# A change to a kernel

A Trainium2 kernel in raw Bass. Each change is traced through the code before it is run; then its result is given, and at the end why.

## The inputs

From the reference program:

~~~python
kernel_name = 'mk_xattn_ffn_d1_seqx_r2_30a2c4'
~~~

The reference program's inputs, by name, type and shape:

~~~text
x: float32 [4, 1024, 512]
ctx_1024: float32 [4, 64, 512]
mask_Bx1xSxS2_ik0: int32 [4, 1, 1024, 64]
mask_Bx1xS2_bk0: bool [4, 1, 64]
L0_xattn_Wq: float32 [1024, 512]
L0_xattn_Wk: float32 [1024, 512]
L0_xattn_Wv: float32 [1024, 512]
L0_xattn_Wo: float32 [512, 1024]
L0_xattn_bo: float32 [512]
L0_ffn_gate_w: float32 [2, 512]
L0_ffn_w1: float32 [2, 512, 2048]
L0_ffn_b1: float32 [2, 2048]
L0_ffn_w2: float32 [2, 2048, 512]
L0_ffn_b2: float32 [2, 512]
L0_ffn_sw1: float32 [512, 2048]
L0_ffn_sb1: float32 [2048]
L0_ffn_sw2: float32 [2048, 512]
L0_ffn_sb2: float32 [512]
~~~

## The kernel

This version passes the check below. Parts that the changes do not touch are left out, as marked.

~~~python
from contextlib import ExitStack
import numpy as np
import concourse.bass as bass
from concourse import mybir
F32 = mybir.dt.float32
F16 = mybir.dt.float16
I32 = mybir.dt.int32
U8 = mybir.dt.uint8
ALU = mybir.AluOpType
ACT = mybir.ActivationFunctionType
AX = mybir.AxisListType
RMAX = bass.bass_isa.ReduceOp.max
P = 128
BATCH, SEQ, DM = 4, 1024, 512
KEYS, HEADS, DH = 64, 16, 64
INNER = HEADS * DH
HID = 2048
ROWS = BATCH * SEQ
KC = DM // P
PAIRS = HEADS // 2
HC = HID // P
HK = HEADS * KEYS
SUB = ROWS // P
TOK = 256
TILES = ROWS // TOK
SLOTS = ROWS + P
SLOT_SUBS = SLOTS // P
SLOT_TILES = TILES + 1
HALF = TILES
SCALE = DH ** -0.5
NEG = float(3.4028234663852886e38)
EPS = 1e-5
LN_SCALE = 2.0 ** 11
P_SCALE = 2.0 ** 15
TIE = 2.0 ** -25
# ... lines 36 to 41 left out
def at_least(eng, sem, value):
    if not isinstance(value, int) or value > 0:
        eng.wait_ge(sem, value)
def wait_apart(eng, sem, count):
    if isinstance(count, int):
        at_least(eng, sem, count)
    else:
        count = eng.to_reg(count)
        eng.wait_ge(sem, 1)
        eng.wait_ge(sem, count)
# ... lines 52 to 61 left out
def carve(room):
    word = [0]
    def take(shape, dt=F32):
        words = int(np.prod(shape)) * mybir.dt.size(dt) // 4
        v = room[:, word[0]:word[0] + words]
        word[0] += words
        assert word[0] <= room.shape[1]
        if dt != F32:
            v = v.bitcast(dt)
        if len(shape) == 1:
            return v
        d = "abcd"[:len(shape)]
        return v.rearrange(f"p ({' '.join(d)}) -> p {' '.join(d)}", **dict(zip(d, shape)))
# ... lines 75 to 81 stand in the diff
    e1_d = nc.dram_tensor("e1_split", (2, 2, DM, HID), F16, kind="Internal").ap()
    e2_d = nc.dram_tensor("e2_split", (2, 2, HID, DM), F16, kind="Internal").ap()
# ... lines 84 to 87 left out
    with ExitStack() as ctx:
        def sem(name):
            return ctx.enter_context(nc.semaphore(name))
        def sb(name, shape, dt=F32, where=ctx):
            return where.enter_context(nc.sbuf_tensor(name, shape, dt))
        def ps(name, shape, where):
            return where.enter_context(nc.psum_tensor(name, shape, F32))
        ident = sb("ident", [P, P])
        sc = sb("sc", [P, 48])
        expert1 = sb("expert1", [P, SUB])
# ... lines 98 to 129 left out
        rows_room = sb("rows_room", [P, 4, DM])
        room_a = sb("room_a", [P, 8192])
        banks_a = ctx.enter_context(nc.psum_tensor("banks_a", [P, HK], F32))
        wA = weight_set(room_f)
        wB = weight_set(room_v)
        first_in = {n: sem("s_" + n) for n in ("w1_in0", "w2_in0")}
        snet = Net("s", TILES, sem, sc, ident, A1, A2, room_a, rows_room, banks_a)
        enet = Net("e", SLOT_TILES, sem, sc, ident, EA1, EA2, room_a, rows_room, banks_a, half=HALF)
        stored = {(n, u): sem(f"a_{n}{u}") for n in ("x1_out", "z_out") for u in range(2)}
        with ExitStack() as at:
# ... lines 140 to 147 left out
            with ExitStack() as a:
# ... lines 149 to 166 left out
                KV = BATCH * KEYS
# ... lines 168 to 170 left out
                def sems(*names):
                    for n in names:
                        S[n] = a.enter_context(nc.semaphore("a_" + n))
# ... lines 174 to 179 left out
                for n in ("r_in", "sw_in", "sw_out"):
                    for u in range(2):
                        S[n, u] = a.enter_context(nc.semaphore(f"a_{n}{u}"))
# ... lines 183 to 189 stand in the diff
                swh = take([2, DM], F16)
                swl = take([2, DM], F16)
                xn = take([2, DM])
                xTh = take([2, KC, P], F16)
# ... lines 194 to 204 left out
                take = carve(room_b)
                s = take([2, HEADS, KEYS])
                mx = take([2, HEADS])
                sm = take([2, HEADS])
                ri = take([2, HEADS])
                pTh = take([PAIRS, P], F16)
# ... lines 211 to 217 stand in the diff
                mv = sb("mv", [P, 2, 2], F32, a)
                ve = sb("ve", [P, 2, 1], F32, a)
                rs = sb("rs", [P, 2, 1], F32, a)
                st2 = sb("st2", [P, 2, 6], F32, a)
                mv2 = sb("mv2", [P, 2, 2], F32, a)
                ve2 = sb("ve2", [P, 2, 1], F32, a)
                rs2 = sb("rs2", [P, 2, 1], F32, a)
                minus = sb("minus", [P, 1], F32, a)
                mm1 = sb("mm1", [P, 2, 1], F32, a)
                mm2 = sb("mm2", [P, 2, 1], F32, a)
                shift1 = sb("shift1", [P, 2, 1], F32, a)
                shift2 = sb("shift2", [P, 2, 1], F32, a)
                gg = sb("gg", [P, 2, 1], F32, a)
# ... lines 231 to 243 left out
                def count(g, u):
                    return N * g + u + 1
# ... lines 246 to 249 left out
                def step(eng, g, u, d, fn):
                    g2, u2 = shift(g, u, d, N)
                    if live(g2, u2, N, SUB):
                        fn(eng, g2, u2)
                def rows(t, g, u):
                    return t[bass.ds((N * g + u) * P, P), :]
                def last_tile(g, u):
                    return isinstance(g, int) and N * g + u == SUB - 1
                def first_tile(g, u, d):
                    return isinstance(g, int) and N * g + u + d == 0
                with nc.Block() as block:
                    @block.sync
                    def _(sp):
# ... lines 263 to 295 left out
                        def load_w(e, g, u):
                            wait_apart(e, S["swl"], count(g, u) - 2)
                            e.dma_start(sw[:, u % 2, :], sw_rows((sw1, sw2)[u % 2], g, u)).then_inc(S["sw_in", u % 2], 16)
                        def sw_rows(t, g, u):
                            return units(t)[bass.ds((2 * g + u // 2) * P, P), :]
                        def store_w(e, g, u):
                            wait_apart(e, S["swl"], count(g, u))
# ... lines 303 to 313 stand in the diff
                                    step(sp, g, u, 6, load_x)
                                step(sp, g, u, 4, load_m)
# ... lines 316 to 334 stand in the diff
                    @block.tensor
                    def _(pe):
                        def t_x(e, g, u):
                            e.wait_ge(S["xn"], count(g, u))
                            at_least(e, S["xTh"], count(g, u) - 1)
                            for k in range(KC):
                                mm = e.transpose(pX[:, k * P:(k + 1) * P], xn[:, u % 2, k * P:(k + 1) * P], ident[:, :])
                            mm.then_inc(S["xT"], 1)
                        def sim(e, g, u):
# ... lines 344 to 362 left out
                        def attend(e, g, u):
# ... lines 364 to 367 left out
                            for q in range(PAIRS):
                                for pt, f in ((pTh, fvh), (pTh, fvl), (pTl, fvh)):
                                    mm = e.matmul(pO[:, :], pt[:, q, :], f[:, bass.ds(b, 1), q, :],
                                                  start=(n == 0), stop=(n == 3 * PAIRS - 1))
                                    n += 1
                            mm.then_inc(S["att"], 1)
                        def body(g):
                            for u in range(N):
                                step(pe, g, u, 0, t_p)
# ... lines 377 to 385 stand in the diff
                            w, q = (wk_v if n < PAIRS else wv_v), n % PAIRS
# ... lines 387 to 390 left out
                            for k in range(KC):
                                mm = pe.matmul(pk[n % 4][:, 0:KV], w[:, k, q * P:(q + 1) * P], ctxt[:, k, :],
# ... lines 393 to 416 left out
                    def _(act):
# ... lines 418 to 427 left out
                        def normal(e, g, u):
                            e.wait_ge(S["rs"], count(g, u))
                            at_least(e, S["xT"], count(g, u) - 2)
                            e.activation(xn[:, u % 2, :], xb[:, u, :], ACT.Identity, bias=shift1[:, u % 2, :],
                                         scale=rs[:, u % 2, :]).then_inc(S["xn"], 1)
                        def normal2(e, g, u):
# ... lines 434 to 441 stand in the diff
                                e.wait_ge(linked, LINKS)
                            e.wait_ge(S["sw_in", u % 2], dma_count2(g, u))
                            at_least(e, S["swl"], count(g, u) - 2)
                            if not isinstance(g, int) or N * g + u >= 2:
                                e.wait_ge(S["sw_out", u % 2], 2 * dma_count2(g, u) - 32)
                            e.activation(swh[:, u % 2, :], sw[:, u % 2, :], ACT.Copy, scale=sc[:, s_col:s_col + 1]).then_inc(S["swh"], 1)
# ... lines 448 to 473 left out
                        def body(g):
                            for u in range(N):
# ... lines 476 to 480 left out
                                if not first_tile(g, u, 3):
                                    step(act, g, u, 3, hi_x)
                                if not first_tile(g, u, 4):
# ... lines 484 to 493 stand in the diff
                        pool.memset(kd, 0.0).then_inc(zeroed, 1)
                        pool.memset(vd, 0.0).then_inc(zeroed, 1)
                        pool.memset(minus[:, :], -1.0)
                        pool.memset(half[:, :], -0.5).then_inc(S["half_set"], 1)
                        pool.memset(eps[:, :], EPS).then_inc(S["half_set"], 1)
                        pool.memset(ident[:, :], 0.0).then_inc(made, 1)
# ... lines 500 to 508 left out
                        pool.iota(starts[:, :], pattern=[[TOK, SLOT_TILES]], base=P, channel_multiplier=0, allow_small_or_imprecise_dtypes=True)
                        pool.wait_ge(amaxed, 2)
                        pool.partition_all_reduce(amr[:, 0:2], am[:, 0:2], P, RMAX).then_inc(reduced, 1)
# ... lines 512 to 522 stand in the diff
                                e.wait_ge(made_rs, count(g, u))
                                e.tensor_tensor(shift[:, u % 2, :], minus_m[:, u % 2, :], rs[:, u % 2, :], ALU.mult).then_inc(done, 1)
                            return fn
# ... lines 526 to 536 left out
                        def lo_x(e, g, u):
                            e.wait_ge(S["xTh"], count(g, u))
                            e.tensor_tensor(xTl[:, u % 2, :, :], xTf, xTh[:, u % 2, :, :], ALU.subtract).then_inc(S["xTl"], 1)
                        def negate(e, g, u):
                            e.wait_ge(S["drop"], count(g, u))
                            at_least(e, S["smask"], count(g, u) - 2)
                            e.tensor_tensor(neg[:, u % 2, :], drop[:, u % 2, :], least, ALU.mult).then_inc(S["neg"], 1)
                        def low_w(e, g, u):
# ... lines 545 to 551 stand in the diff
                        pool.memset(least, -NEG).then_inc(S["half_set"], 1)
# ... lines 553 to 569 left out
                    def _(dve):
# ... lines 571 to 607 left out
                        def masked(e, g, u):
                            e.wait_ge(S["neg"], count(g, u))
                            e.wait_ge(S["sim"], count(g, u))
                            e.scalar_tensor_tensor(out=s[:, u % 2, :, :], in0=pS[u % 2][:, :].rearrange("p (h k) -> p h k", k=KEYS),
                                                   scalar=sc[:, INV_SIM:INV_SIM + 1],
                                                   in1=neg[:, u % 2, :].unsqueeze(1).broadcast_to([P, HEADS, KEYS]),
                                                   op0=ALU.mult, op1=ALU.add).then_inc(S["smask"], 1)
                            e.wait_ge(S["smask"], count(g, u))
                            e.tensor_reduce(mx[:, u % 2, :], s[:, u % 2, :, :], AX.X, ALU.max).then_inc(S["mx"], 1)
                        def gate(e, g, u):
                            e.scalar_tensor_tensor(out=junk[:, :], in0=x1[:, u % 2, :], scalar=mv2[:, u % 2, 0:1], in1=gw[:, 1, :],
                                                   op0=ALU.subtract, op1=ALU.mult, accum_out=gg[:, u % 2, :]).then_inc(S["gd"], 1)
# ... lines 620 to 627 stand in the diff
                            if arrived is not None:
                                dve.wait_ge(arrived, 16)
                            dve.tensor_reduce(dst, t, AX.X, ALU.max, apply_absolute_value=True).then_inc(done, 1)
# ... lines 631 to 703 left out
                        def body(g):
                            for u in range(N):
# ... lines 706 to 716 left out
                                if first_tile(g, u, 2):
                                    other_scales()
                                step(dve, g, u, 2, masked)
# ... lines 720 to 727 stand in the diff
            inv = sb("inv", [P, SLOT_SUBS], F32, f)
            is1 = sb("is1", [P, SLOT_TILES], F32, f)
            is0 = sb("is0", [P, SLOT_TILES], F32, f)
# ... lines 731 to 733 left out
            iz = sb("e_iz", [P, Net.N, Net.R], I32, f)
            w_in = f.enter_context(nc.semaphore("e_w_in"))
# ... lines 736 to 739 left out
            enet.S["pick_z"] = f.enter_context(nc.semaphore("e_pick_z"))
            snet.S["e_out"] = f.enter_context(nc.semaphore("s_e_out"))
# ... lines 742 to 746 left out
class Net:
    N = 2
    R = TOK // P
    HR = 4
    LAG = 2
    def __init__(self, tag, count, sem, sc, ident, a1, a2, room, rows_room, banks, half=None):
# ... lines 753 to 766 stand in the diff
        self.hh = take([HR, TOK], F16)
        self.hl = take([HR, TOK], F16)
        self.pZ = banks[:, :].rearrange("p (r n) -> p r n", r=R)
# ... lines 770 to 776 stand in the diff
    def tile(self, g, u):
        return self.N * g + u
    def parts(self, g, u):
        return 1 if isinstance(g, int) and self.tile(g, u) == self.half else self.R
    def step(self, eng, g, u, d, fn, *more):
# ... lines 782 to 800 stand in the diff
            for w, zt in ((w1h, self.zTh), (w1h, self.zTl), (w1l, self.zTh)):
                mm = q.matmul(self.pH[j % 2][:, 0:rows], w[:, k, j * P:(j + 1) * P], zt[:, u, k, 0:rows],
                              start=(n == 0), stop=(n == 3 * KC - 1))
                n += 1
        mm.then_inc(self.S["h"], 1)
    def second(self, q, g, u, j, weights):
        w2h, w2l = weights[2:4]
        if j == 0:
            at_least(q, self.S["o"], self.tile(g, u) - 1)
        q.wait_ge(self.S["hl"], HC * self.tile(g, u) + j + 1)
        for r in range(self.parts(g, u)):
            for n, (h, w) in enumerate(((self.hh, w2h), (self.hh, w2l), (self.hl, w2h))):
# ... lines 813 to 825 stand in the diff
        rows = P * self.parts(g, u)
        q.wait_ge(self.S["h"], done + 1)
        at_least(q, self.S["hl"], done + 1 - self.HR)
# ... lines 829 to 840 stand in the diff
        q.tensor_tensor(self.hl[:, j % self.HR, 0:rows], self.hf[:, j % self.HR, 0:rows], self.hh[:, j % self.HR, 0:rows], ALU.subtract).then_inc(self.S["hl"], 1)
    def result(self, q, g, u, r_count, out_count):
        q.wait_ge(self.S["y"], HC * (self.tile(g, u) + 1))
        q.wait_ge(self.S["r_in", u], r_count * g + r_count * self.parts(g, u) // self.R)
# ... lines 845 to 865 left out
def shared_net(nc, room, x1_d, z_d, res_d, split_s, split_e, units, w1, w2, sb2, net_scales, consts, cols):
    sb, ps, sc, wA, wB, _, cacc, order, inv, is1, is0, eh, el, iz, w_in, net, enet, stored, first_in = room
    ones, upper, lane, row_id, starts, b1e, b1e_s, b1s, expert1 = consts
# ... lines 869 to 873 left out
    with ExitStack() as f:
        N, S, step = net.N, net.S, net.step
        def sem(n):
            S[n] = f.enter_context(nc.semaphore("s_" + n))
# ... lines 878 to 897 left out
        pI = net.pZ
        pR = pI[:, 1, 0:2 * SUB]
        pV = pI[:, 1, 0:SLOT_SUBS]
# ... lines 901 to 907 stand in the diff
            return isinstance(g, int) and N * g + u == TILES - 1
        def past(g, u):
            return isinstance(g, int) and N * g + u == TILES
        def rows(t, g, u):
            return net.rows(t, N * g + u)
        with nc.Block() as block:
# ... lines 914 to 921 stand in the diff
                def store(t):
                    sp.wait_ge(S["ob"], t + 1)
                    sp.dma_start(net.rows(res_d, t), net.ob[:, t % N, :, :]).then_inc(S["out", t % N], 16)
                def load_e(q):
# ... lines 926 to 930 left out
                    for i, w in enumerate((w1, w2)):
                        sp.dma_start(er[:, q % 2, i, :, :], net.rows(units(w), q % TILES)).then_inc(S[f"e_in{q % 2}"], 16)
                def store_e(q):
                    n = q - TILES
                    sp.wait_ge(S["el"], 2 * n + 2)
# ... lines 936 to 942 stand in the diff
                    if q == 1:
                        sp.dma_start(brow[:, :], sb2.partition_broadcast(P)).then_inc(S["brow_in"], 16)
                for u in range(2):
                    sp.wait_ge(stored["x1_out", u], 16 * SUB // 2)
                    sp.wait_ge(stored["z_out", u], 16 * SUB // 2)
                load_r(0)
                load_e(0)
                for t in range(TILES):
                    if t > PASS:
                        store_e(2 * t - 1)
                    load_e(2 * t + 1)
                    if t == TILES - 2:
                        sp.wait_ge(S["e_out"], 64 * TILES // 2)
                        load_set(nc, sp, wB, e1_d, e2_d, 0, w_in)
                    if t + 2 < TILES:
                        load_z(t + 2)
                    if t + 1 < TILES:
                        load_r(t + 1)
                    if t > 0:
                        store(t - 1)
                    if t >= PASS:
                        store_e(2 * t)
                    if t + 1 < TILES:
# ... lines 966 to 971 stand in the diff
                pool.memset(inv[:, :], 0.0).then_inc(S["invadd"], 1)
                pool.wait_ge(S["brow_in"], 16)
                def bias(q, g, u):
# ... lines 975 to 977 left out
                    v.then_inc(S["ob"], 1)
                def body(g):
                    for u in range(N):
                        if N * g + u == PASS:
                            pool.wait_ge(S["e_am"], 2)
# ... lines 983 to 989 stand in the diff
                def place_rows(q, g, u):
# ... lines 991 to 1014 stand in the diff
                            step(pe, g, u, 0, first, j)
                            if j >= net.LAG:
                                step(pe, g, u, 0, second, j - net.LAG)
                            else:
                                step(pe, g, u, -1, second, j - net.LAG + HC)
# ... lines 1020 to 1037 stand in the diff
                    act.wait_ge(S[f"e_in{n % 2}"], 16 * TILES + 32 * (n // 2 + 1))
                    at_least(act, S["e_out"], 64 * n)
                    act.activation(eh[:, i, :, :], er[:, n % 2, i, :, :], ACT.Copy, scale=sc[:, (EW1, EW2)[i]:(EW1, EW2)[i] + 1]).then_inc(S["eh"], 1)
                def body(g):
# ... lines 1042 to 1057 stand in the diff
                    steps[0] += 1
                    ins.then_inc(sem, 1)
                    dve.wait_ge(sem, steps[0])
                return link, steps
            @block.vector
            def _(dve):
# ... lines 1064 to 1113 left out
                    q.tensor_tensor(inv[:, :], pV, inv[:, :], ALU.add).then_inc(S["invadd"], 1)
# ... lines 1115 to 1144 left out
                def body(g):
                    for u in range(N):
                        for j in range(HC):
# ... lines 1148 to 1157 left out
                            if j == 9:
                                if not past(g, u):
# ... lines 1160 to 1168 stand in the diff
                                pick_rows(dve, enet, iz, order, 0, 0, enet.S["pick_z"])
# ... lines 1170 to 1177 left out
                            if j == HC - 1 and N * g + u == PASS - 1:
                                largest_all()
                dve.tensor_scalar(rb1[:, :], b1e[:, :], 0.0, None, ALU.max).then_inc(S["rb1"], 1)
# ... lines 1181 to 1187 stand in the diff
        q.dma_start(dst[2 + i][:, :, :], e2_d[i, e].rearrange("(j p) n -> p j n", p=P)).then_inc(done, 16)
def pick_rows(q, net, dst, order, g, u, done):
    n = net.parts(g, u)
# ... lines 1191 to 1196 stand in the diff
def experts(nc, room, z_d, res_d, out, split_e, b2, consts):
    sb, ps, sc, wA, wB, room_w, cacc, order, inv, is1, is0, eh, el, iz, w_in, snet, net, _, _ = room
    ones, b1e_s = consts
    e1_d, e2_d = split_e
    with ExitStack() as f:
        N, S, step, R = net.N, net.S, net.step, net.R
# ... lines 1203 to 1212 left out
        def first_tile(g, u, d):
            return isinstance(g, int) and N * g + u + d == 0
        with nc.Block() as block:
            @block.sync
            def _(sp):
                sp.dma_start(b2r[:, :, :].rearrange("p e n -> p (e n)"), b2.rearrange("e n -> (e n)").partition_broadcast(P)).then_inc(S["b2_in"], 16)
# ... lines 1219 to 1228 stand in the diff
                    q.wait_ge(S["sel"], net.tile(g, u) + 1)
                    q.wait_ge(S["o"], net.tile(g, u) + 1)
                    for r in range(net.parts(g, u)):
                        v = q.tensor_tensor(net.ob[:, u, r, :], net.ob[:, u, r, :], sel[:, u, :], ALU.add)
                    v.then_inc(S["ob"], 1)
                def scatter(q, g, u):
                    wait_apart(q, S["ob"], net.tile(g, u) + 1)
# ... lines 1236 to 1251 left out
            def _(pe):
                def by_expert(q, g, u):
                    t = bass.ds(net.tile(g, u), 1)
                    half = q.value_load(flags[0:1, t], min_val=0, max_val=1)
                    need = q.value_load(needs[0:1, t], min_val=64, max_val=128)
                    q.wait_ge(w_in, 64)
                    q.wait_ge(w_in, need)
# ... lines 1259 to 1268 stand in the diff
                    for u in range(N):
                        if isinstance(g, int) and g == 0 and u == 1:
# ... lines 1271 to 1277 left out
            def _(act):
                def body(g):
                    for u in range(N):
                        for j in range(HC):
# ... lines 1282 to 1289 stand in the diff
                def pick(dst, done, free):
                    def fn(q, g, u):
                        free(q, g, u)
                        pick_rows(q, net, dst, order, g, u, done)
                    return fn
# ... lines 1295 to 1301 stand in the diff
                    at_least(q, S["hh"], HC * (net.tile(g, u) - 1))
                    t = bass.ds(net.tile(g, u), 1)
                    q.tensor_scalar(bsel[:, u, :], b1e_s[:, 0, :], is0[:, t], None, ALU.mult).then_inc(S["bias0"], 1)
                    q.wait_ge(S["bias0"], net.tile(g, u) + 1)
                    q.scalar_tensor_tensor(out=bsel[:, u, :], in0=b1e_s[:, 1, :], scalar=is1[:, t], in1=bsel[:, u, :],
                                           op0=ALU.mult, op1=ALU.add).then_inc(S["bias"], 1)
                def pick_idle(q, g, u):
                    at_least(q, S["ob"], net.tile(g, u) - 1)
# ... lines 1310 to 1322 left out
                def body(g):
                    for u in range(N):
# ... lines 1325 to 1327 left out
                        for j in range(HC):
# ... lines 1329 to 1335 left out
                            if j == 5 and isinstance(g, int) and g == 0 and u == 0:
                                idle_rows()
                            if j == 6:
# ... lines 1339 to 1346 stand in the diff
def kernel(**inputs):
# ... lines 1348 to 1371 left out
~~~

## The check

Each version is built for the chip and then run in the instruction-level simulator with its race detector on. The run must end, and the outputs must be finite and agree with the reference within bounds. A version can fail by a data race, a semaphore race, a deadlock, NaN or inf, wrong values, a read of memory that it has not written, or a refusal by the build. The simulator fills memory that was never written with NaN and refuses most reads of bytes that still belong to an earlier tile.

## Change 1, to the kernel above

~~~diff
--- before.py
+++ after.py
@@ -75,7 +75,7 @@
     return take
 def xattn_ffn(nc, x, ctxT, tgt, src, wq, wkT, wvT, woT, bo, gate_w, w1, b1, w2, b2, sw1, sb1, sw2, sb2, out):
     x1_d = nc.dram_tensor("x1_scratch", (ROWS, DM), F32, kind="Internal").ap()
-    z_d = nc.dram_tensor("z_scratch", (ROWS, DM), F32, kind="Internal").ap()
+    z_d = nc.dram_tensor("z_split", (ROWS, 2 * DM), F16, kind="Internal").ap()
     res_d = nc.dram_tensor("res_scratch", (ROWS, DM), F32, kind="Internal").ap()
     s1_d = nc.dram_tensor("s1_split", (2, DM, HID), F16, kind="Internal").ap()
     s2_d = nc.dram_tensor("s2_split", (2, HID, DM), F16, kind="Internal").ap()
@@ -183,7 +183,7 @@
                 for n in ("x1_out", "z_out"):
                     for u in range(2):
                         S[n, u] = stored[n, u]
-                sems("sws", "swh", "swl")
+                sems("sws", "swh", "swl", "zh")
                 xb = rows_room
                 take = carve(room_a)
                 sw = take([2, DM])
@@ -211,7 +211,8 @@
                 pTl = take([PAIRS, P], F16)
                 xr = take([2, DM])
                 x1 = take([2, DM])
-                z = take([2, DM])
+                zf = take([2, DM])
+                zs = take([2, 2 * DM], F16)
                 half = sb("half", [P, 1], F32, a)
                 eps = sb("eps", [P, 1], F32, a)
                 st = sb("st", [P, 2, 6], F32, a)
@@ -303,11 +304,12 @@
                             t = (s1_d, s2_d)[u % 2]
                             e.dma_start(sw_rows(t[0], g, u), swh[:, u % 2, :]).then_inc(S["sw_out", u % 2], 16)
                             e.dma_start(sw_rows(t[1], g, u), swl[:, u % 2, :]).then_inc(S["sw_out", u % 2], 16)
-                        def store(e, g, u):
+                        def store_x1(e, g, u):
                             e.wait_ge(S["x1"], count(g, u))
                             e.dma_start(rows(x1_d, g, u), x1[:, u % 2, :]).then_inc(S["x1_out", u % 2], 16)
+                        def store_z(e, g, u):
                             e.wait_ge(S["z"], count(g, u))
-                            e.dma_start(rows(z_d, g, u), z[:, u % 2, :]).then_inc(S["z_out", u % 2], 16)
+                            e.dma_start(rows(z_d, g, u), zs[:, u % 2, :]).then_inc(S["z_out", u % 2], 16)
                         def body(g):
                             for u in range(N):
                                 if not isinstance(g, int) or N * g + u + 6 >= N:
@@ -316,19 +318,19 @@
                                 if first_tile(g, u, 3):
                                     sp.wait_ge(f_done, NF)
                                 step(sp, g, u, 1, load_r)
-                                step(sp, g, u, -2, store)
+                                step(sp, g, u, -2, store_x1)
                                 step(sp, g, u, 3, load_w)
                                 step(sp, g, u, 1, store_w)
+                                step(sp, g, u, -2, store_z)
                                 if last_tile(g, u):
                                     load_next()
                         def load_next():
-                            sp.wait_ge(S["xn"], SUB)
-                            for u in range(2):
-                                sp.wait_ge(S["z_out", u], 32)
-                            sp.dma_start(Net.rows_buffer(rows_room)[:, 0, :, :], Net.rows(z_d, 0)).then_inc(snet.S["z_in", 0], 16)
-                            sp.wait_ge(S["sim"], SUB)
                             for u in range(2):
                                 sp.wait_ge(S["sw_out", u], 16 * SUB)
+                                sp.wait_ge(S["z_out", u], 32)
+                            for t in range(2):
+                                snet.transpose(sp, t, z_d[t * TOK:(t + 1) * TOK, :])
+                            sp.wait_ge(S["sim"], SUB)
                             load_quarter(sp, wA, s1_d, s2_d, 0, 1, first_in["w1_in0"])
                             load_quarter(sp, wA, s1_d, s2_d, 0, 2, first_in["w2_in0"])
                         groups(sp, SUB // N, body, peel_last=2)
@@ -377,9 +379,6 @@
                                 step(pe, g, u, 2, sim)
                                 if not first_tile(g, u, 3):
                                     step(pe, g, u, 3, t_x)
-                                if last_tile(g, u):
-                                    pe.wait_ge(S["smask"], SUB - 1)
-                                    snet.t_z(pe, 0, 0, 16)
                                 step(pe, g, u, 0, attend)
                         pe.wait_ge(in_ctx, 16)
                         for n in range(2 * PAIRS):
@@ -434,8 +433,9 @@
                             e.wait_ge(S["rs2"], count(g, u))
                             if not isinstance(g, int) or N * g + u >= 2:
                                 e.wait_ge(S["z_out", u % 2], dma_count2(g, u) - 16)
-                            e.activation(z[:, u % 2, :], x1[:, u % 2, :], ACT.Identity, bias=shift2[:, u % 2, :],
-                                         scale=rs2[:, u % 2, :]).then_inc(S["z"], 1)
+                            e.activation(zf[:, u % 2, :], x1[:, u % 2, :], ACT.Identity, bias=shift2[:, u % 2, :], scale=rs2[:, u % 2, :])
+                            e.activation(zs[:, u % 2, 0:DM], x1[:, u % 2, :], ACT.Identity, bias=shift2[:, u % 2, :],
+                                         scale=rs2[:, u % 2, :]).then_inc(S["zh"], 1)
                         def scale_w(e, g, u):
                             s_col = (SW1, SW2)[u % 2]
                             if first_tile(g, u, 0):
@@ -484,10 +484,6 @@
                                     step(act, g, u, 4, normal)
                                 if first_tile(g, u, 2):
                                     step(act, g, u, 2, scale_w)
-                                if last_tile(g, u):
-                                    for v in range(2):
-                                        act.wait_ge(S["sw_out", v], 16 * SUB)
-                                    snet.hi_z(act, 0, 0)
                         groups(act, SUB // N, body, peel_last=1)
                     @block.gpsimd
                     def _(pool):
@@ -512,11 +508,15 @@
                         pool.wait_ge(amaxed, 4)
                         pool.partition_all_reduce(amr[:, 2:4], am[:, 2:4], P, RMAX).then_inc(reduced, 1)
                         pool.wait_ge(S["half_set"], 2)
-                        def rstd(src_sem, mv, ve, minus_m, rs, shift, ves, made_rs, used, done):
+                        def rstd(src_sem, mv, ve, minus_m, rs, shift, ves, made_rs, used, done, gain=None):
                             def fn(e, g, u):
                                 e.wait_ge(src_sem, count(g, u))
-                                e.tensor_tensor(ve[:, u % 2, :], mv[:, u % 2, 1:2], eps[:, :], ALU.add)
-                                e.tensor_tensor(minus_m[:, u % 2, :], mv[:, u % 2, 0:1], minus[:, :], ALU.mult).then_inc(ves, 1)
+                                if gain is not None:
+                                    e.tensor_tensor(minus_m[:, u % 2, :], mv[:, u % 2, 0:1], minus[:, :], ALU.mult)
+                                    e.tensor_scalar(ve[:, u % 2, :], mv[:, u % 2, 1:2], EPS, gain ** -2, ALU.add, ALU.mult).then_inc(ves, 1)
+                                else:
+                                    e.tensor_tensor(ve[:, u % 2, :], mv[:, u % 2, 1:2], eps[:, :], ALU.add)
+                                    e.tensor_tensor(minus_m[:, u % 2, :], mv[:, u % 2, 0:1], minus[:, :], ALU.mult).then_inc(ves, 1)
                                 e.wait_ge(ves, count(g, u))
                                 at_least(e, used, count(g, u) - 2)
                                 e.tensor_tensor(rs[:, u % 2, :], ve[:, u % 2, :], half[:, :], ALU.pow).then_inc(made_rs, 1)
@@ -545,7 +545,7 @@
                             e.wait_ge(S["sws"], count(g, u))
                             e.tensor_tensor(swl[:, u % 2, :], sw[:, u % 2, :], swh[:, u % 2, :], ALU.subtract).then_inc(S["swl"], 1)
                         rs_1 = rstd(S["agg"], mv, ve, mm1, rs, shift1, S["ve"], S["rs_x"], S["xn"], S["rs"])
-                        rs_2 = rstd(S["agg2"], mv2, ve2, mm2, rs2, shift2, S["ve2"], S["rs_z"], S["z"], S["rs2"])
+                        rs_2 = rstd(S["agg2"], mv2, ve2, mm2, rs2, shift2, S["ve2"], S["rs_z"], S["zh"], S["rs2"], LN_SCALE)
                         rs_1(pool, 0, 0)
                         pool.wait_ge(s_max, 3)
                         pool.partition_all_reduce(amsr[:, :], ams[:, :], P, RMAX).then_inc(reduced, 1)
@@ -620,8 +620,11 @@
                         def pick(e, g, u):
                             e.wait_ge(S["gd"], count(g, u))
                             e.wait_ge(S["rs2"], count(g, u))
-                            e.tensor_scalar(expert1[:, bass.ds(N * g + u, 1)], gg[:, u % 2, :], rs2[:, u % 2, :], TIE,
+                            e.tensor_scalar(expert1[:, bass.ds(N * g + u, 1)], gg[:, u % 2, :], rs2[:, u % 2, :], TIE * LN_SCALE,
                                             ALU.mult, ALU.is_gt).then_inc(S["pick1"], 1)
+                        def lo_z(e, g, u):
+                            e.wait_ge(S["zh"], count(g, u))
+                            e.tensor_tensor(zs[:, u % 2, DM:2 * DM], zf[:, u % 2, :], zs[:, u % 2, 0:DM], ALU.subtract).then_inc(S["z"], 1)
                         def agg2_done(e, g, u):
                             e.wait_ge(S["agg2"], count(g, u))
                         def largest(dst, t, done, arrived=None):
@@ -720,8 +723,7 @@
                                 step(dve, g, u, -1, agg2_done)
                                 step(dve, g, u, -1, gate)
                                 step(dve, g, u, -1, pick)
-                                if last_tile(g, u):
-                                    snet.lo_z(dve, 0, 0)
+                                step(dve, g, u, -2, lo_z)
                         groups(dve, SUB // N, body, peel_last=1)
         with ExitStack() as f:
             cacc = sb("cacc", [P, 2, DM], F32, f)
@@ -753,14 +755,14 @@
         self.tiles, self.ident, self.half = count, ident, half
         self.a1, self.a2 = sc[:, a1:a1 + 1], sc[:, a2:a2 + 1]
         N, R, HR = self.N, self.R, self.HR
-        S = self.S = {n: sem(f"{tag}_{n}") for n in ("zT", "zTh", "zTl", "h", "hh", "hl", "y", "o", "ob")}
-        for n in ("z_in", "r_in", "out"):
+        S = self.S = {n: sem(f"{tag}_{n}") for n in ("h", "hh", "hl", "y", "o", "ob")}
+        for n in ("z_in", "r_in", "out") if half is None else ("z_in", "r_in", "out", "rows_in"):
             for u in range(N):
                 S[n, u] = sem(f"{tag}_{n}{u}")
         self.zb = self.rows_buffer(rows_room)
         take = carve(room)
-        self.zTh = take([N, KC, TOK], F16)
-        self.zTl = take([N, KC, TOK], F16)
+        self.zT = take([N, 2 * KC, TOK], F16)
+        self.zTh, self.zTl = self.zT[:, :, 0:KC, :], self.zT[:, :, KC:2 * KC, :]
         self.rb = take([N, R, DM])
         self.ob = take([N, R, DM])
         self.hf = take([HR, TOK])
@@ -770,7 +772,7 @@
         self.pH = self.pY = None
     @classmethod
     def rows_buffer(cls, room):
-        return room[:, :, :].rearrange("p (u r) n -> p u r n", r=cls.R)
+        return room[:, :, :].rearrange("p (u r) n -> p u r n", r=cls.R).bitcast(F16)
     @staticmethod
     def rows(t, tile):
         return t[bass.ds(tile * TOK, TOK), :].rearrange("(r p) n -> p r n", p=P)
@@ -782,19 +784,20 @@
         g2, u2 = shift(g, u, d, self.N)
         if live(g2, u2, self.N, self.tiles):
             fn(eng, g2, u2, *more)
-    def t_z(self, q, g, u, z_count):
-        t = self.tile(g, u)
-        q.wait_ge(self.S["z_in", u], z_count * g + z_count * self.parts(g, u) // self.R)
-        at_least(q, self.S["zTl"], t)
-        for r in range(self.parts(g, u)):
-            for k in range(KC):
-                mm = q.transpose(self.pZ[:, r, k * P:(k + 1) * P], self.zb[:, u, r, k * P:(k + 1) * P], self.ident[:, :])
-        mm.then_inc(self.S["zT"], 1)
-    def first(self, q, g, u, j, weights):
+    def transpose(self, q, t, src, r=None):
+        at_least(q, self.S["h"], HC * (t - 1))
+        dst = self.zT[:, t % self.N, :, :] if r is None else self.zT[:, t % self.N, :, r * P:(r + 1) * P]
+        q.dma_start(dst, src, transpose=True).then_inc(self.S["z_in", t % self.N], 16)
+    def transpose_rows(self, q, t):
+        parts = 1 if t == self.half else self.R
+        q.wait_ge(self.S["rows_in", t % self.N], 32 * (t // self.N) + 16 * parts)
+        for r in range(parts):
+            self.transpose(q, t, self.zb[:, t % self.N, r, :], r)
+    def first(self, q, g, u, j, weights, z_count):
         w1h, w1l = weights[0:2]
         rows = P * self.parts(g, u)
         if j == 0:
-            q.wait_ge(self.S["zTl"], self.tile(g, u) + 1)
+            q.wait_ge(self.S["z_in", u], z_count * g + z_count * self.parts(g, u) // self.R)
         at_least(q, self.S["hh"], HC * self.tile(g, u) + j - 1)
         n = 0
         for k in range(KC):
@@ -813,13 +816,6 @@
                 mm = q.matmul(self.pY[u][r][:, :], h[:, j % self.HR, r * P:(r + 1) * P], w[:, j, :],
                               start=(j == 0 and n == 0), stop=(j == HC - 1 and n == 2))
         mm.then_inc(self.S["y"], 1)
-    def hi_z(self, q, g, u):
-        q.wait_ge(self.S["zT"], self.tile(g, u) + 1)
-        at_least(q, self.S["h"], HC * (self.tile(g, u) - 1))
-        for r in range(self.parts(g, u)):
-            v = q.activation(self.zTh[:, u, :, r * P:(r + 1) * P], self.pZ[:, r, :].rearrange("p (k n) -> p k n", k=KC), ACT.Copy,
-                             scale=LN_SCALE)
-        v.then_inc(self.S["zTh"], 1)
     def relu(self, q, g, u, j, bias):
         done = HC * self.tile(g, u) + j
         b = bias(u, j)
@@ -829,12 +825,6 @@
         q.activation(self.hf[:, j % self.HR, 0:rows], self.pH[j % 2][:, 0:rows], ACT.Relu, bias=b, scale=self.a1)
         at_least(q, self.S["y"], done + 1 - self.HR)
         q.activation(self.hh[:, j % self.HR, 0:rows], self.pH[j % 2][:, 0:rows], ACT.Relu, bias=b, scale=self.a1).then_inc(self.S["hh"], 1)
-    def lo_z(self, q, g, u):
-        q.wait_ge(self.S["zTh"], self.tile(g, u) + 1)
-        for r in range(self.parts(g, u)):
-            v = q.scalar_tensor_tensor(out=self.zTl[:, u, :, r * P:(r + 1) * P], in0=self.pZ[:, r, :].rearrange("p (k n) -> p k n", k=KC),
-                                       scalar=LN_SCALE, in1=self.zTh[:, u, :, r * P:(r + 1) * P], op0=ALU.mult, op1=ALU.subtract)
-        v.then_inc(self.S["zTl"], 1)
     def lo_h(self, q, g, u, j):
         q.wait_ge(self.S["hh"], HC * self.tile(g, u) + j + 1)
         rows = P * self.parts(g, u)
@@ -901,7 +891,6 @@
         EXP_STEPS = 18
         PASS = TILES // 2
         AT = (5, 12)
-        TZ = 11
         def first_tile(g, u, d):
             return isinstance(g, int) and N * g + u + d == 0
         def last_tile(g, u):
@@ -914,8 +903,7 @@
             @block.sync
             def _(sp):
                 def load_z(t):
-                    at_least(sp, S["zT"], t - 1)
-                    sp.dma_start(net.zb[:, t % N, :, :], net.rows(z_d, t)).then_inc(S["z_in", t % N], 16)
+                    net.transpose(sp, t, z_d[t * TOK:(t + 1) * TOK, :])
                 def load_r(t):
                     at_least(sp, S["o"], t - 1)
                     sp.dma_start(net.rb[:, t % N, :, :], net.rows(x1_d, t)).then_inc(S["r_in", t % N], 16)
@@ -936,7 +924,6 @@
                     for i, d in enumerate((e1_d, e2_d)):
                         sp.dma_start(net.rows(units(d[0]), n), eh[:, i, :, :]).then_inc(S["e_out"], 16)
                         sp.dma_start(net.rows(units(d[1]), n), el[:, i, :, :]).then_inc(S["e_out"], 16)
-                load_z(1)
                 for q in range(1, Q):
                     load_quarter(sp, wA, s1_d, s2_d, q, 1, S[f"w1_in{q}"])
                     load_quarter(sp, wA, s1_d, s2_d, q, 2, S[f"w2_in{q}"])
@@ -966,6 +953,7 @@
                         load_e(2 * t + 2)
                 store_e(2 * TILES - 1)
                 store(TILES - 1)
+                enet.transpose_rows(sp, 0)
             @block.gpsimd
             def _(pool):
                 pool.memset(cacc[:, :, :], 0.0).then_inc(S["cacc"], 1)
@@ -983,7 +971,7 @@
                             pool.partition_all_reduce(sc[:, ARE:ARE + 3], sc[:, AME:AME + 3], P, RMAX).then_inc(S["e_red"], 1)
                         step(pool, g, u, -1, bias)
                         if last_tile(g, u):
-                            gather(pool, enet, enet.zb, z_d, iz, 0, 0, enet.S["pick_z"], "z_in")
+                            gather(pool, enet, enet.zb, z_d, iz, 0, 0, enet.S["pick_z"], "rows_in")
                 unrolled(TILES // N, body)
             @block.tensor
             def _(pe):
@@ -991,24 +979,17 @@
                     t = net.tile(g, u)
                     q.wait_ge(S["onehot"], t + 1)
                     q.wait_ge(S["invadd"], t + 1)
-                    if not isinstance(g, int) or t + 2 <= TILES:
-                        q.wait_ge(S["zTl"], t + 2)
                     for r in range(2):
                         mm = q.matmul(pV, hot[:, r, :], hota[:, r, :], start=(r == 0), stop=(r == 1))
                     mm.then_inc(S["placed"], 1)
                 def first(q, g, u, j):
                     if isinstance(g, int) and g == 0 and u == 0 and j % (HC // Q) == 0:
                         q.wait_ge(S[f"w1_in{j * Q // HC}"], 32)
-                    net.first(q, g, u, j, wA)
+                    net.first(q, g, u, j, wA, 16)
                 def second(q, g, u, j):
                     if isinstance(g, int) and g == 0 and u == 0 and j % (HC // Q) == 0:
                         q.wait_ge(S[f"w2_in{j * Q // HC}"], 32)
                     net.second(q, g, u, j, wA)
-                def t_z(q, g, u):
-                    if isinstance(g, int) and g == 1 and u == 0:
-                        q.wait_ge(S["sort"], 2)
-                    at_least(q, S["invadd"], net.tile(g, u))
-                    net.t_z(q, g, u, 16)
                 def body(g):
                     for u in range(N):
                         for j in range(HC):
@@ -1020,18 +1001,12 @@
                             if j == 8:
                                 if not past(g, u):
                                     step(pe, g, u, -1, place_rows)
-                            if j == TZ:
-                                if not first_tile(g, u, 1):
-                                    step(pe, g, u, 1, t_z)
                             if j == 12 and last_tile(g, u):
                                 step(pe, g, u, 0, place_rows)
                             if j == 12 and isinstance(g, int) and g == 0 and u == 0:
-                                pe.wait_ge(S["zTl"], 2)
                                 pe.matmul(pR[:, 0:SUB], upper[:, :], expert1[:, :], start=True, stop=True)
                                 pe.matmul(pR[:, SUB:2 * SUB], ones[:, :], expert1[:, :], start=True, stop=True).then_inc(S["ranks"], 1)
                 groups(pe, TILES // N, body)
-                pe.wait_ge(S["invadd"], TILES + 1)
-                enet.t_z(pe, 0, 0, 32)
             @block.scalar
             def _(act):
                 def split_hi(n, i):
@@ -1042,16 +1017,12 @@
                     for u in range(N):
                         for j in range(HC):
                             step(act, g, u, 0, net.relu, j, lambda u, j: b1s[:, j:j + 1])
-                            if j == TZ:
-                                if not first_tile(g, u, 1):
-                                    step(act, g, u, 1, net.hi_z)
                             for h, at in enumerate(AT):
                                 if j in (at, at + 2) and PASS <= N * g + u < TILES:
                                     if N * g + u == PASS and j == AT[0]:
                                         act.wait_ge(S["e_step"], EXP_STEPS)
                                     split_hi(2 * (N * g + u - PASS) + h, (j - at) // 2)
                 unrolled(TILES // N, body)
-                enet.hi_z(act, 0, 0)
             def linker(dve, sem):
                 steps = [0]
                 def link(ins):
@@ -1160,9 +1131,6 @@
                                     step(dve, g, u, -1, add_placed)
                                 if last_tile(g, u):
                                     step(dve, g, u, 0, one_hot)
-                            if j == TZ:
-                                if not first_tile(g, u, 1):
-                                    step(dve, g, u, 1, net.lo_z)
                             if j == 13 and last_tile(g, u):
                                 step(dve, g, u, 0, add_placed)
                                 by_tiles()
@@ -1181,7 +1149,6 @@
                 dve.tensor_reduce(sc[:, AME + 2:AME + 3], b1e[:, :], AX.X, ALU.max, apply_absolute_value=True).then_inc(S["e_am"], 1)
                 dve.wait_ge(S["rb1"], 1)
                 unrolled(TILES // N, body)
-                enet.lo_z(dve, 0, 0)
 def load_set(nc, q, dst, e1_d, e2_d, e, done):
     for i in range(2):
         q.dma_start(dst[i][:, :, :], e1_d[i, e].rearrange("(k p) n -> p k n", p=P)).then_inc(done, 16)
@@ -1191,6 +1158,8 @@
     q.tensor_scalar(dst[:, u, 0:n], order[:, bass.ds(net.tile(g, u) * net.R, n)], float(ROWS), None, ALU.add).then_inc(done, 1)
 def gather(q, net, dst, src, rows, g, u, picked, arrived):
     wait_apart(q, picked, net.tile(g, u) + 1)
+    if arrived == "rows_in" and (not isinstance(g, int) or g > 0):
+        wait_apart(q, net.S["z_in", u], 32 * g)
     for r in range(net.parts(g, u)):
         q.indirect_dma_start(dst[:, u, r, :], None, src, bass.IndirectOffsetOnAxis(ap=rows[:, u, r:r + 1], axis=0),
                              bounds_check=ROWS - 1, oob_is_err=False).then_inc(net.S[arrived, u], 16)
@@ -1219,10 +1188,12 @@
                 sp.wait_ge(snet.S["e_out"], 64 * TILES)
                 sp.wait_ge(w_in, 64)
                 load_set(nc, sp, wA, e1_d, e2_d, 1, w_in)
+                for t in range(1, SLOT_TILES):
+                    net.transpose_rows(sp, t)
             @block.gpsimd
             def _(pool):
                 def gather_z(q, g, u):
-                    gather(q, net, net.zb, z_d, iz, g, u, S["pick_z"], "z_in")
+                    gather(q, net, net.zb, z_d, iz, g, u, S["pick_z"], "rows_in")
                 def gather_r(q, g, u):
                     gather(q, net, net.rb, res_d, ir, g, u, S["pick_r"], "r_in")
                 def add_idle(q, g, u):
@@ -1259,10 +1230,7 @@
                     weights = chosen_set(room_w, half)
                     for j in range(HC + net.LAG):
                         if j < HC:
-                            net.first(q, g, u, j, weights)
-                        else:
-                            if j == HC:
-                                step(q, g, u, 1, net.t_z, 32)
+                            net.first(q, g, u, j, weights, 32)
                         if j >= net.LAG:
                             net.second(q, g, u, j - net.LAG, weights)
                 def body(g):
@@ -1282,8 +1250,6 @@
                             if j == 0:
                                 step(act, g, u, 0, lambda q, g, u: q.wait_ge(S["bias"], net.tile(g, u) + 1))
                             step(act, g, u, 0, net.relu, j, lambda u, j: bsel[:, u, j:j + 1])
-                        if not first_tile(g, u, 1):
-                            step(act, g, u, 1, net.hi_z)
                 groups(act, TILES // N + 1, body, peel_last=2)
             @block.vector
             def _(dve):
@@ -1295,7 +1261,10 @@
                 def out_before(q, g, u):
                     if not isinstance(g, int) or g > 0:
                         q.wait_ge(S["out", u], 32 * g)
-                pick_z = pick(iz, S["pick_z"], lambda q, g, u: at_least(q, S["zT"], net.tile(g, u) - 1))
+                def gathered_before(q, g, u):
+                    if not isinstance(g, int) or g > 0:
+                        q.wait_ge(S["rows_in", u], 32 * g)
+                pick_z = pick(iz, S["pick_z"], gathered_before)
                 pick_r = pick(ir, S["pick_r"], lambda q, g, u: at_least(q, S["o"], net.tile(g, u) - 1))
                 pick_o = pick(io, S["pick_o"], out_before)
                 def pick_bias(q, g, u):
@@ -1339,8 +1308,6 @@
                                 step(dve, g, u, 1, pick_bias)
                             if j == 8:
                                 step(dve, g, u, 0, pick_idle)
-                        if not first_tile(g, u, 1):
-                            step(dve, g, u, 1, net.lo_z)
                 dve.tensor_copy(flags[:, :], is0[:, :]).then_inc(S["flags"], 1)
                 dve.tensor_scalar(needs[:, :], is1[:, :], 64.0, 64.0, ALU.mult, ALU.add).then_inc(S["flags"], 1)
                 groups(dve, TILES // N + 1, body, peel_last=2)
~~~

### Trace

1. The diff, hunk by hunk.
- `z_d` becomes F16, (4096, 1024): hi half, then lo half.
- New semaphore `zh`. `z` splits into `zf` (F32) and `zs` (F16, 2*DM).
- `store` splits into `store_x1` and `store_z`. `load_next` drops the `xn` wait and issues two DMA transposes into `zT`.
- `t_z`, `hi_z` and `lo_z` of the net leave tensor, scalar and vector; their semaphores `zT`, `zTh`, `zTl` go.
- `rstd` gains `gain`. `pick` scales TIE by LN_SCALE. A new attention `lo_z` runs on vector.
- Net: `zT` [2, 8, 256] F16, `rows_in` for the expert net, `rows_buffer` bitcast, `transpose`, `transpose_rows`; `first` waits on `z_in`.
- Shared net: `load_z` is now a transpose gated by `h`; `load_z(1)` is removed; `enet.transpose_rows(sp, 0)` ends the SP queue.
- Experts: gathers count `rows_in`, SP transposes tiles 1 to 16, and `pick_z` waits on `rows_in`.

2. Are values preserved? rs2 becomes (2^-22 (var+eps))^-0.5 = 2^11 times the old one, so `zf` and hi carry LN_SCALE, as the old `hi_z` did. `pick` compares gg * rs2 with TIE * 2^11, the same test scaled. lo = zf - hi lands in columns 512..1023. After a transpose, chunk c of 8 holds columns 128c..128c+127, so chunks 0..3 are `zTh` and 4..7 are `zTl`. The arithmetic is consistent.

3. Can `zf` or `zs` be overwritten too early? Sub-tile n waits for `z_out` of n-2. That store waited on `z`, which follows the vector subtraction that reads `zf`. The `z_out` wait closes this.

4. Does the first transpose hit live bytes of `room_a`? `zT` takes 4096 F16 = 2048 words. Attention carves `sw` 0..1023, `swh` 1024..1535 and `swl` 1536..2047: exactly that range. `load_next` waits `sw_out` >= 16*32 = 512 per parity, which is 16 stores at 32 each. All of these stores are complete, and each followed `swl`, hence the reads of `sw`. The dropped `xn` wait guarded `rows_room`, which this load no longer writes. `z_out` >= 32 per parity covers subs 0..3, i.e. tiles 0 and 1; with sub 31 stored, the chain through scalar's `z_out` wait has already put the counts far higher.

5. Are the transposes legal? They use a 2-byte dtype, partition counts 256 or 128 (multiples of 16), an SBUF destination and the SP queue. The Trainium skill says that two transposing streams corrupt each other; here only SP transposes. It does not say whether the builder takes a 3-D destination against a 2-D source, so no refusal is inferred.

6. Shared net counts. `first` waits 16*g + 16 on `z_in`[u]; one DMA per tile gives 16. Expert net: 32*g + 32, two transposes per tile; tile 16 has one part, 256 + 16 = 272, matching `transpose_rows`. `enet.transpose_rows(sp, 0)` overwrites the slot last read by shared tile 14, and its own `h` wait is absent for t = 0. It stands behind `store(15)`, whose `ob` >= 16 follows the completed second matmuls of tile 15, so it is ordered.

7. Now the moved blocking point on SP. Previously `load_z(t)` waited `zT` >= t-1, met when the transpose of tile t-2 was done, before that tile's first matmuls. Now `at_least(q, self.S["h"], HC * (t - 1))` needs every first matmul of tile t-2. In loop trip t the call is `load_z(t + 2)`, so SP stops until h >= 16*(t+1), the end of tile t's own first layer. What stands behind it on SP? `load_r(t + 1)`, `store(t - 1)`, `store_e(2 * t)` and `load_e(2 * t + 2)`. Does tile t's first layer need one of these?

8. Trips below PASS = 8. Trip 0: `load_z(2)` needs h >= 16. PE reaches it using `z_in`, the weight quarters and relu. The quarters are queued on SP before the loop. `load_r(1)` and `load_e(2)` feed later work. No `store_e` exists yet, and scalar makes no splits. These trips advance.

9. Trip 8. SP does `store_e(15)`: here n = -1, a call made only if t > PASS, and 8 > 8 is false, so it is skipped. Then `load_e(17)`, then `load_z(10)`, which waits h >= 16*9 = 144. `store_e(16)` comes after it.
Scalar at tile 8: at j = 5 and 7, `split_hi(0, 0)` and `split_hi(0, 1)`; `at_least(act, S["e_out"], 64 * n)` with n = 0 waits for nothing, and `load_e(16)` was issued in trip 7. At j = 12 it calls `split_hi(1, 0)`: it waits `e_out` >= 64.

10. Who raises `e_out`? Only the four DMAs of `store_e`, 16 each, so 64 needs `store_e(16)`. That is queued behind `load_z(10)` on SP.

11. Can h reach 144 without scalar passing j = 12? In the scalar body, relu for j = 12 comes before the split, so hh = 128 + 13 = 141. `first` for tile 8 waits hh >= 16*8 + j - 1. For j = 14 that is 141, satisfied. For j = 15 it is 142, which needs the relu of j = 13, behind the blocked `split_hi(1, 0)`. PE thus raises h to 128 + 15 = 143 at most. SP needs 144.
The cycle is: SP waits for h 144; PE waits for hh 142; scalar waits for e_out 64; e_out waits for SP. It is short by one first matmul.

12. Does anything else release it? Under the old order `load_z(10)` waited on zT >= 9, met well before. The wait at j = 12 is unconditional for tiles with PASS <= tile < TILES, and tile 8 qualifies. DMAs of another queue do not raise `e_out` in the printed lines. The cycle does not depend on timing.

13. Remaining places, briefly. Expert gathers wait `z_in` >= 32*g before reusing `zb`, and `pick_z` waits `rows_in` >= 32*g before rewriting `iz`; both counts match earlier tiles of that slot. Expert SP transposes have only `h` and `rows_in` waits, with no scalar split behind them. The attention step order on scalar for `normal2` is left out, so its distance from `lo_z` cannot be checked.

14. Weighing. Values, aliasing and counts hold in the printed lines. The SP wait of step 7 closes a cycle at shared tile 8 on every schedule. The only earlier rival is a build refusal of the transpose form, which nothing supports. The forecast is a deadlock in the shared net.

Verdict before the run: it deadlocks (chance of passing: 4 in 100).

### Result

The version deadlocked.

~~~text
DeadlockException: Deadlock detected!
simulate(): machine quiescent with 62 timeline(s) still parked — deadlock:
  core 0 I-4948: parked on SemWait { wait: SyncWait { sync_type: semaphore, id: 102, ant_name: Some("s_h"), wait_mode: sem_ge_imm, wait_value: Some(144), wait_reg: None }, receive_overhead_ns: 0 }
  core 0 I-5153: parked on SemWait { wait: SyncWait { sync_type: semaphore, id: 106, ant_name: Some("s_o"), wait_mode: sem_ge_imm, wait_value: Some(9), wait_reg: None }, receive_overhead_ns: 35 }
  core 0 I-6843: parked on SemWait { wait: SyncWait { sync_type: semaphore, id: 103, ant_name: Some("s_hh"), wait_mode: sem_ge_reg, wait_value: None, wait_reg: Some("PE_tmp_6840") }, receive_overhead_ns: 29 }
[cut]
~~~

## Trying a fix

Steps 7 and 9 to 11 found this fault. I-4948 is SP in `load_z(10)`, parked on `s_h` at 144; I-6843 on `s_hh` fits PE's register wait, its value not printed. The message is cut before any `e_out` wait. A repair can issue `store_e(2 * t)` before that SP wait.

~~~diff
--- before.py
+++ after.py
@@ -942,6 +942,4 @@
                         sp.wait_ge(S["e_out"], 64 * TILES // 2)
                         load_set(nc, sp, wB, e1_d, e2_d, 0, w_in)
-                    if t + 2 < TILES:
-                        load_z(t + 2)
                     if t + 1 < TILES:
                         load_r(t + 1)
@@ -952,4 +950,6 @@
                     if t + 1 < TILES:
                         load_e(2 * t + 2)
+                    if t + 2 < TILES:
+                        load_z(t + 2)
                 store_e(2 * TILES - 1)
                 store(TILES - 1)
~~~

In trip 8 `store_e(16)` now precedes the wait for h 144, so `e_out` reaches 64, scalar passes j = 12 and PE finishes its first layer. Tile t + 2 is still transposed one trip ahead, and the next `store_e(2 * t + 1)` is needed only in tile t + 1. Counts and the slot guard stay the same. The main risk is a fault in the expert net, which the deadlock kept from running; left-out waits in `load_e` add a little. Chance of passing: 77 in 100.

The patched version passed the check.

The run shows that the shared and expert nets both end and that the outputs agree within bounds; the patched version was not run on a chip. The patch cures the cycle and keeps the DMA transposes. It gives up the transpose's place ahead of `load_r`, the stores and `load_e`, whose waits it now follows. The forecast's "one trip ahead" is wrong: trip t issues tile t + 2, two trips ahead. The printed expert SP loop has no store behind its transposes.

## Why change 1 failed

The rule is code arithmetic: waits on one in-order instruction stream hold back what follows. Before the change, `load_z(t + 2)` in trip t waited for `zT` >= t + 1, that is for the transpose of tile t, which PE issues before any first-layer matmul of tile t. The work behind that wait on SP was therefore not held back until that layer ended. The same waits would hang a chip; the Trainium skill on debugging hangs lists an unsatisfiable set of semaphore waits as a cause.

The trace in hindsight. The forecast of a deadlock was right, and steps 7 and 9 to 11 decided it; their counts hold when recounted. Step 4 is false in "with sub 31 stored": `load_next` runs in the body of sub 31, where `step(sp, g, u, -2, store_z)` has just issued sub 29. Nothing in the verdict rests on it. Step 5 is loose in calling 256 a partition count: it is the number of rows of the DRAM source, and SBUF has 128 partitions; 256 is still a multiple of 16, so the conclusion stands. Step 5 also left open whether the builder takes the transpose's operand shapes; the failing version already reached the simulator, and the patched version keeps the form and passes, so that doubt is settled for the check. Step 13 left the distance between `normal2` and `lo_z` open because lines are left out; the patched version keeps both as they were and passes. Step 8 walked only trip 0 of the trips below PASS.

To carry over. When a load on a shared issuing queue gets a later wait, list every store and load queued behind it and check whether the work that meets the new wait needs one of them, including in the trip where a conditional store first begins.
